# A change to a kernel

A Trainium2 kernel in raw Bass. Each change is traced through the code before it is run; then its result is given, and at the end why.

## The inputs

The reference program's inputs, by name, type and shape:

~~~text
L0_attn_x: float32 [2, 512, 256]
L0_attn_w_qkv: float32 [768, 256]
L0_attn_w_out: float32 [256, 256]
L0_ffn_Wg: float32 [16, 256]
L0_ffn_W1: float32 [16, 176, 256]
L0_ffn_W3: float32 [16, 176, 256]
L0_ffn_W2: float32 [16, 256, 176]
L0_ffn_Ws1: float32 [352, 256]
L0_ffn_Ws3: float32 [352, 256]
L0_ffn_Ws2: float32 [256, 352]
L0_c: float32 [2, 256]
L0_wmod: float32 [256, 1536]
L1_attn_Wq: float32 [256, 256]
L1_attn_bq: float32 [256]
L1_attn_Wk: float32 [16, 256]
L1_attn_bk: float32 [16]
L1_attn_Wv: float32 [16, 256]
L1_attn_bv: float32 [16]
L1_attn_Wo: float32 [256, 256]
L1_attn_bo: float32 [256]
L1_ffn_w12: float32 [8, 256, 256]
L1_ffn_w3: float32 [8, 256, 128]
L1_ffn_router_w: float32 [8, 256]
L1_ffn_expert_bias: float32 [8]
L1_ffn_sw1: float32 [1024, 256]
L1_ffn_sw2: float32 [1024, 256]
L1_ffn_sw3: float32 [256, 1024]
L1_c: float32 [2, 256]
L1_wmod: float32 [256, 1536]
~~~

## The kernel

This version passes the check below. Parts that the changes do not touch are left out, as marked.

~~~python
from contextlib import ExitStack
import numpy as np
import concourse.bass as bass
from concourse import mybir
F32 = mybir.dt.float32
F32R = mybir.dt.float32r
BF16 = mybir.dt.bfloat16
I32 = mybir.dt.int32
ACT = mybir.ActivationFunctionType
ALU = mybir.AluOpType
X = mybir.AxisListType.X
P = 128
B, S, D = 2, 512, 256
KC = D // P
NT = S // P
H, DH = 16, 16
UNITS = B * H
WIN = 64
KEYS0 = P + WIN
NEG = -2.0 ** 100
EPS = 1e-5
SCALE = DH ** -0.5
VW = 2 * DH
OC = H * VW // P
ROWS = 4 * DH
ROWSM = ROWS + 2
MAX_BANK = [4, 6]
Y1_BANK = 2
SHIFT_BANK = 5
LOGIT_BANK = 7
GATE_BANK = [(6, 7), (7, 6)]
SLOTS = 4
QUADS = UNITS // SLOTS
BQ = QUADS // B
# ... lines 35 to 39 left out
O_BANK = [[6, 7], [6, 6]]
Y0_BANK = [[4, 5], [7, 7]]
XT_BANK = [[(4, 5), (6, 7)], [(4, 5), (2, 3)], [(6, 7), (6, 7)], [(7, 0), (2, 3)]]
SPAN0 = NT * KEYS0
EXPERTS = [16, 8]
INTER = [176, 128]
SHARED = [352, 1024]
SHT = [-(-n // P) for n in SHARED]
TILES = [SHT[l] + EXPERTS[l] * INTER[l] // P for l in range(2)]
GR = 16
EG = P // GR
HALVES = [n // EG for n in EXPERTS]
TW = 2 * D + D
SELK = 32
TAIL = [3, 2]
EARLY = 3
EU = 2 * EARLY
CONSTS = 36
RSQRT_MAGIC = float(0x5F3759DF)
def build(nc, io, out):
    ctx = ExitStack()
    with ctx:
        def sb(name, shape, dt=F32):
            return ctx.enter_context(nc.sbuf_tensor(name, shape, dt))
        def sem(name):
            return ctx.enter_context(nc.semaphore(name))
        PS = ctx.enter_context(nc.psum_tensor("PS", [P, 8, 512], F32))
        q_scr = [nc.dram_tensor(f"q{l}_scr", [UNITS, ROWSM, S], F32, kind="Internal").ap() for l in range(2)]
        k0_scr = nc.dram_tensor("k0_scr", [UNITS, 2, DH, S], F32, kind="Internal").ap()
        k1_scr = nc.dram_tensor("k1_scr", [B, 2, DH, S], F32, kind="Internal").ap()
# ... lines 70 to 119 left out
        qk = [sb(f"qk_slot{s}", [P, 2 * S + WIN], F32R) for s in range(SLOTS)]
        k1 = sb("k1", [P, B, S], F32R)
        q_masked = sb("q_masked", [P, SLOTS * S], F32R)
        qm = [q_masked[:, s * S:(s + 1) * S] for s in range(SLOTS)]
        V = sb("V", [P, NT, UNITS, DH])
# ... lines 125 to 209 left out
        out_written = sem("out_written")
        at = []
        for l in range(2):
            at.append({n: sem(f"at{l}_{n}") for n in (
                "qk0", "qk1", "qk2", "qk3", "qm", "s", "mxd", "mt", "mhi", "mlo", "mw0", "mw1", "st", "p", "vs", "o", "oe",
                "rd", "on", "od", "oz", "oh", "ol")})
        ff = []
# ... lines 217 to 221 left out
        LOOPS = [(TILES[l] - TAIL[l]) // 2 for l in range(2)]
        SPANS = [[(2, LOOPS[0])], [(2, SHT[1] // 2), (SHT[1] // 2, LOOPS[1])]]
# ... lines 224 to 226 left out
        def apart(l, i):
            return isinstance(i, int) and (2 <= i < 4 or i > TILES[l] - TAIL[l])
        def weights(l, i, s):
            return fwE[i % 2] if apart(l, i) else fwR[s]
        def tail(l):
            n, first = TAIL[l], TILES[l] - TAIL[l]
            return [(2 * first + k, k // n, first + k % n) for k in range(2 * n)]
        def routed(l, p, s):
            return 2 * p + s >= SHT[l]
        block = ctx.enter_context(nc.Block())
        def store_maxima(eng, l, b):
            for part, done in ((0, "mhi"), (1, "mlo")):
                eng.wait_ge(at[l][done], b + 1)
                eng.dma_start(q_scr[l][b * H:(b + 1) * H, ROWS + part, :].rearrange("u (t q) -> u t q", q=P),
                              mxT[part][:, b, :].bitcast(F32)).then_inc(at[l][f"mw{b}"], 16)
        @block.sync
        def _(sp):
            def load(name, dst, src):
                sp.dma_start(dst, src).then_inc(loaded[name], 16)
# ... lines 246 to 272 left out
            def load_ffn(l, p, s, i):
                if not (isinstance(p, int) and p == 0):
                    sp.wait_ge(ff[l]["split"], 2 * p + s - 1)
                sp.dma_start(fw[s][:, :], io[f"ffn{l}"][bass.ds(i, 1), :, :].rearrange("a p n -> (a p) n"))\
                    .then_inc(ff[l][f"w{s}"], 16)
            def load_ffn_rest(l):
                with sp.Fori(2, TILES[l] // 2) as p:
                    for s in range(2):
                        load_ffn(l, p, s, 2 * p + s)
                if TILES[l] % 2:
                    load_ffn(l, TILES[l] // 2, 0, TILES[l] - 1)
# ... lines 284 to 298 left out
            def load_keys_major(l, u):
                s = u % SLOTS
                if u >= SLOTS:
                    sp.wait_ge(at[l]["st"], u - 3)
                sp.dma_start(qk[s][0:ROWSM, 0:S].bitcast(F32), q_scr[l][u, :, :]).then_inc(at[l][f"qk{s}"], 16)
                if l == 0:
                    rows = k0_scr[u, :, :, :].rearrange("r d t -> (r d) t")
                    for half in range(2):
                        sp.dma_start(qk[s][half * ROWS // 2:(half + 1) * ROWS // 2, S + WIN:].bitcast(F32), rows)\
                            .then_inc(at[l][f"qk{s}"], 16)
            def load_attention(l):
                for b in range(B):
                    sp.wait_ge(at[l][f"mw{b}"], 16 * 2)
                    for u in range(b * H, (b + 1) * H):
                        load_keys_major(l, u)
                        if u in (H + 5, H + 10):
                            s = (u - H) // 10
                            load_ffn(l, 1, s, 2 + s)
# ... lines 317 to 332 left out
            for b in range(B):
                for r in range(2):
                    sp.dma_start(k1[32 * r:32 * r + 32, b, :].bitcast(F32),
                                 k1_scr[b, :, :, :].rearrange("l r t -> (l r) t")).then_inc(k1_loaded, 16)
            sp.wait_ge(ff[0]["split"], TILES[0])
            for s in range(2):
                load_ffn(1, 0, s, s)
            store_maxima(sp, 1, 0)
            sp.wait_ge(at[0]["st"], UNITS)
            load_attention(1)
            load_ffn_rest(1)
# ... lines 344 to 350 left out
        @block.gpsimd
        def _(pool):
            order = [0]
            def then(ins):
                order[0] += 1
                ins.then_inc(pool_order, 1)
                pool.wait_ge(pool_order, order[0])
            for tile in [cparts[:, :, :, :], V1[:, :, :, :], zeroR[:, :].bitcast(F32), k1[:, :, :].bitcast(F32), zeroB[:, :]] \
                    + [t[:, :].bitcast(F32) for t in qk] + [t[:, :, :] for t in Vs]:
                nc.gpsimd.memset(tile, 0.0).then_inc(consts, 1)
            pool.wait_ge(loaded["ident"], 16)
            nc.gpsimd.tensor_copy(identB[:, :], ident[:, :]).then_inc(consts, 1)
            pool.wait_ge(loaded["mask"], 16)
            for to, (start, end) in ((0, (0, 2)), (2, (1, 3)), (4, (2, 5))):
                nc.gpsimd.tensor_copy(maskB[:, to * KEYS0:(to + end - start) * KEYS0],
                                      mask_raw[:, start * KEYS0:end * KEYS0]).then_inc(consts, 1)
            pool.wait_ge(loaded["csel"], 16)
            nc.gpsimd.tensor_copy(cselR[:, :, :].rearrange("p h q -> p (h q)"), csel_raw).then_inc(consts, 1)
            pool.wait_ge(consts, CONSTS - 14)
            for tile in [V1[:, :, :, DH:DH + 1]] + [t[:, :, DH:DH + 1] for t in Vs]:
                nc.gpsimd.memset(tile, 1.0).then_inc(consts, 1)
            for i, rows in enumerate([k1[ROWS:ROWSM, :, :]] + [t[ROWS:ROWSM, S + WIN:] for t in qk]):
                pool.wait_ge(consts, CONSTS - 5 + i)
                nc.gpsimd.memset(rows.bitcast(F32), 1.0).then_inc(consts, 1)
            pool.wait_ge(consts, CONSTS)
            for name, pair, raw in (("wout0", wout[0], w_flat[:, 0:OC, :]), ("wq1", wq1, w_flat[:, 0:KC, :]),
                                    ("wout1", wout[1], w_flat[:, 0:OC, :])):
                pool.wait_ge(loaded[name], 16)
                then(nc.gpsimd.tensor_copy(pair[0][:, :, :], raw))
                nc.gpsimd.tensor_tensor(pair[1][:, :, :], raw, pair[0][:, :, :].bitcast(F32), ALU.subtract)\
                    .then_inc(split, 1)
            def ge(s, value):
                if not (isinstance(value, int) and value <= 0):
                    pool.wait_ge(s, value)
            def take_values(g):
                if g >= 2:
                    pool.wait_ge(at[0]["o"], g - 1)
                for s in range(SLOTS):
                    nc.gpsimd.tensor_tensor(Vs[SLOTS * (g % 2) + s][:, :, 0:DH], V[:, :, SLOTS * g + s, :],
                                            zeroR[:, 0:NT * DH].bitcast(F32).rearrange("p (t d) -> p t d", d=DH), ALU.add)\
                        .then_inc(at[0]["vs"], 1)
            def out_low(l, g):
                pool.wait_ge(at[l]["oh"], g + 1)
                b, c = g // BQ, g % BQ
                nc.gpsimd.tensor_tensor(oT[b][1][:, c, :], oN, oT[b][0][:, c, :].bitcast(F32), ALU.subtract)\
                    .then_inc(at[l]["ol"], 1)
            def attention(l):
                if l == 0:
                    pool.wait_ge(v_taken, 2 * B)
                    take_values(0)
                for g in range(QUADS):
                    if l == 0 and g + 1 < QUADS:
                        take_values(g + 1)
                    out_low(l, g)
                    if g in (2, 3, QUADS - 2):
                        i = min(g - 2, 2)
                        weights_low(l, i, i % 2)
            def weights_low(l, i, s):
                f = ff[l]
                if isinstance(i, int) and i < 2:
                    pool.wait_ge(f[f"w{s}"], 16)
                    pool.wait_ge(f["hi_w"], i + 1)
                else:
                    pool.wait_ge(f["hi_w"], i + 1)
                w = weights(l, i, s)
                nc.gpsimd.tensor_tensor(w[1], fw[s][:, :], w[0].bitcast(F32), ALU.subtract)\
                    .then_inc(f["split"], 1)
            def early_unit(l, u, b):
                f = ff[l]
                pool.wait_ge(f["hi"], u + 1)
                nc.gpsimd.tensor_tensor(hidR[b][1], hid[b], hidR[b][0].bitcast(F32), ALU.subtract)\
                    .then_inc(f["early_lo"], 1)
            for l in range(2):
                attention(l)
                for u in range(EU):
                    early_unit(l, u, u % 2)
                    if u == EARLY - 1:
                        weights_low(l, EARLY, EARLY % 2)
                with pool.Fori(2, LOOPS[l]) as p:
                    for s in range(2):
                        weights_low(l, 2 * p + s, s)
                for i in range(2 * LOOPS[l], TILES[l]):
                    weights_low(l, i, i % 2)
        @block.tensor
        def _(pe):
            def ge(s, value):
                if not (isinstance(value, int) and value <= 0):
                    pe.wait_ge(s, value)
            PASSES = ((0, 0), (0, 1), (1, 0))
            def product(dst, left, right, chunks, **flags):
                n, total = 0, chunks * len(PASSES)
                for c in range(chunks):
                    for a, b in PASSES:
                        ins = nc.tensor.matmul(dst, left(a, c), right(b, c), start=n == 0, stop=n == total - 1)
                        n += 1
                return ins
            def shifts(l, j, bank):
                col = (0, 1, 3, 4)[j // 2] * D + (j % 2) * P
                for k in range(KC):
                    ins = nc.tensor.matmul(PS[:, bank, (l * 8 + j) * B:(l * 8 + j + 1) * B], wmod[l][:, k, col:col + P],
                                           sc[:, l, k, :], start=k == 0, stop=k == KC - 1)
                return ins
            pe.wait_ge(sc_done, 1)
            pe.wait_ge(loaded["wmod0a"], 16)
            for j in range(4):
                ins = shifts(0, j, 7)
            ins.then_inc(mod_ps, 1)
            def shifts_rest0():
                pe.wait_ge(loaded["wmod0b"], 16)
                pe.wait_ge(v_taken, 2 * B)
                for j in range(4, 8):
                    ins = shifts(0, j, SHIFT_BANK)
                ins.then_inc(mod_ps, 1)
            def shifts1():
                pe.wait_ge(loaded["wmod1"], 16)
                for j in range(8):
                    ins = shifts(1, j, 7)
                ins.then_inc(mod_ps, 1)
            def gates(l, which=(0, 1)):
                pe.wait_ge(scb_done, l + 1)
                if l == 0:
                    pe.wait_ge(loaded["wmod0b"], 16)
                    pe.wait_ge(v_taken, 2 * B)
                for g in which:
                    for b in range(B):
                        col = (2, 5)[g] * D
                        for k in range(KC):
                            ins = nc.tensor.matmul(PS[:, GATE_BANK[l][g], b * D:(b + 1) * D],
                                                   scb[:, k * B + b, :],
                                                   wmod[l][:, k, col:col + D], start=k == 0, stop=k == KC - 1)
                if 1 in which:
                    ins.then_inc(mod_ps, 1)
            def norm_transposes(n, batches=range(B)):
                for b in batches:
                    pe.wait_ge(xn_ready[b], n + 1)
                    if n == 0:
                        pe.wait_ge(loaded["ident"], 16)
                    if n == 2 and b == 0:
                        pe.wait_ge(shifts1_taken, 1)
                    if n == 2 and b == 1:
                        pe.wait_ge(h_ready[0], 2 * n + 2)
                    if n == 3 and b == 0:
                        pe.wait_ge(at[1]["p"], UNITS - 1)
                    if b == 1 and n < 2:
                        pe.wait_ge(modT_taken, (1, 2)[n])
                    for c in range(KC):
                        for t in range(NT):
                            ins = nc.tensor.transpose(PS[:, XT_BANK[n][b][c], t * P:(t + 1) * P],
                                                      xnb[1 - b if n == 2 else b][:, t, c * P:(c + 1) * P], ident[:, :])
                    ins.then_inc(xt_ready, 1)
            norm_transposes(0)
            BANK0 = ((0, 1, 2, 3, 4, 5), (5, 6, 7, 5, 6, 7))
            def project0(b, m):
                if m == 0:
                    pe.wait_ge(hl_ready, 2 * b + 2)
                    pe.wait_ge(wqkv_ready, 1)
                if b and m == 0:
                    pe.wait_ge(v_taken, 2)
                if b and m >= 3:
                    pe.wait_ge(q0F_ready, m - 2)
                bank = BANK0[b][m]
                if m < 4:
                    product(PS[:, bank, :], lambda a, c: wqkv[a][:, c, m * P:(m + 1) * P],
                            lambda a, c: hR[a][:, c, b, :], KC).then_inc(proj, 1)
                    return
                for j in range(2):
                    t = 2 * (m - 4) + j
                    ins = product(PS[:, bank, j * D:(j + 1) * D], lambda a, c: hR[a][:, c, b, t * P:(t + 1) * P],
                                  lambda a, c: wqkv[a][:, c, 2 * D:3 * D], KC)
                ins.then_inc(proj, 1)
            def project1(b, m):
                if m == 0:
                    pe.wait_ge(hl_ready, 2 * (4 + b) + 2)
                    pe.wait_ge(split, 2)
                if m >= 2:
                    pe.wait_ge(loaded["wkv1"], 16)
                    pe.wait_ge(h_ready[b], 2 * 2 + 2)
                if (b, m) == (0, 1):
                    pe.wait_ge(h_ready[1], 2 * 2 + 2)
                elif b and m != 1:
                    pe.wait_ge(qF_ready, {2: 3, 0: 3, 3: 5}[m])
                elif b:
                    pe.wait_ge(qF_ready, 4)
                bank = BANKS1[b][m]
                if m < 2:
                    ins = product(PS[:, bank, :], lambda a, c: wq1[a][:, c, m * P:(m + 1) * P],
                                  lambda a, c: hR[a][:, c, b, :], KC)
                elif m == 2:
                    for c in range(KC):
                        ins = nc.tensor.matmul(PS[:, bank, :], wkv1[:, c, 0:P], hF[:, c, b, :],
                                               start=c == 0, stop=c == KC - 1)
                else:
                    for t in range(NT):
                        for c in range(KC):
                            ins = nc.tensor.matmul(PS[:, bank, t * DH:(t + 1) * DH], hF[:, c, b, t * P:(t + 1) * P],
                                                   wkv1[:, c, P:], start=c == 0, stop=c == KC - 1)
                ins.then_inc(proj, 1)
            def filler(count, bank):
                for _ in range(count):
                    nc.tensor.matmul(PS[:, bank, :], zeroB[:, :], maskB[:, 0:S], start=True, stop=True)
            def scores(l, g, s, b):
                a = at[l]
                u = 4 * g + s
                ge(a["qm"], u + 1)
                if l == 0:
                    k = qkR[0][:, bass.ds(2 + (g - BQ * b) // 2, 1), :].rearrange("p m t -> p (m t)")
                    for t in range(NT):
                        bank, col = 2 * (s % 2) + t // 2, (t % 2) * KEYS0
                        if t % 2 == 0:
                            ge(a["mxd"], 2 * (u - 2) + t // 2 + 1)
                            nc.tensor.matmul(PS[:, bank, 0:2 * KEYS0], identB[:, :], mask0[t // 2], start=True, stop=True)
                        before = WIN * (t > 0)
                        ins = nc.tensor.matmul(PS[:, bank, col + WIN - before:col + KEYS0], qm[s][:, t * P:(t + 1) * P],
                                               k[:, t * P - before:(t + 1) * P], start=False, stop=True,
                                               skip_group_check=True)
                        if t % 2:
                            ins.then_inc(a["s"], 1)
                    return
                ge(a["mxd"], 3 * (u - 1))
                first = 3 * (s % 2)
                def products(qt):
                    bank, col = BANK1[qt]
                    nc.tensor.matmul(PS[:, first + bank, col:col + WIDTH1[qt]], qm[s][:, qt * P:(qt + 1) * P],
                                     q1R[b][0][:, 2, 0:WIDTH1[qt]], start=col == 0, stop=True, skip_group_check=col > 0)
                def masked(qt):
                    bank, col = BANK1[qt]
                    return nc.tensor.matmul(PS[:, first + bank, col + qt * P:col + WIDTH1[qt]], identB[:, :],
                                            mask1[:, 0:WIDTH1[qt] - qt * P], start=False, stop=True, skip_group_check=True)
                products(0)
                products(1)
                masked(0)
                masked(1).then_inc(a["s"], 1)
                products(2)
                products(3)
                masked(2).then_inc(a["s"], 1)
                masked(3).then_inc(a["s"], 1)
            def max_rows(l, b):
                a = at[l]
                pe.wait_ge(a["mxd"], (2, 3)[l] * H * (b + 1))
                if b:
                    pe.wait_ge(a["mlo"], 1)
                nc.tensor.transpose(PS[0:H * NT, MAX_BANK[l], 0:P], nmx[:, b * H * NT:(b + 1) * H * NT], ident[:, :])\
                    .then_inc(a["mt"], 1)
            def local_maxima(beside):
                pe.wait_ge(consts, CONSTS)
                pe.wait_ge(qlo, 4)
                for b in range(B):
                    if b:
                        pe.wait_ge(v_taken, 2)
                        filler(8, 4)
                    pe.wait_ge(qhi, (4, 6)[b])
                    for s in range(SLOTS):
                        scores(0, BQ * b, s, b)
                        for work in beside[b][s]:
                            work()
                    if b:
                        max_rows(0, 0)
                        pe.wait_ge(qhi, 4 * B)
                    with pe.Fori(BQ * b + 1, BQ * (b + 1)) as g:
                        for s in range(SLOTS):
                            scores(0, g, s, b)
                max_rows(0, 1)
            def causal_maxima():
                later = {1: (0, 1), 3: (1, 2), 5: (1, 0), 7: (1, 1), 9: (1, 3)}
                project1(0, 2)
                pe.wait_ge(y_gated, 2 * B * 2)
                project1(0, 3)
                project1(0, 0)
                filler(6, 3)
                norm_transposes(2, (1,))
                filler(6, 3)
                pe.wait_ge(qhi, 4 * B + 2)
                for i in range(H):
                    if i == 1:
                        pe.wait_ge(v1_taken, 1)
                    elif i == 8:
                        pe.wait_ge(qhi, 4 * B + 3)
                    scores(1, i // SLOTS, i % SLOTS, 0)
                    if i in later:
                        project1(*later[i])
                pe.wait_ge(qhi, 4 * B + 6)
                pe.wait_ge(v1_taken, 2)
                for s in range(SLOTS):
                    scores(1, BQ, s, 1)
                    if s % 2:
                        gates(1, (s // 2,))
                pe.wait_ge(gate_taken, 4)
                max_rows(1, 0)
                with pe.Fori(BQ + 1, 2 * BQ) as g:
                    for s in range(SLOTS):
                        scores(1, g, s, 1)
                filler(7, 7)
                max_rows(1, 1)
            def keys_major(l, u):
                a = at[l]
                s, b = u % SLOTS, u // H
                pe.wait_ge(a[f"qk{s}"], (48, 16)[l] * (u // SLOTS + 1))
                if u >= 2:
                    pe.wait_ge(a["p"], u - 1)
                if l == 0:
                    for kb in range(NT):
                        bank, col = 2 * (s % 2) + kb // 2, (kb % 2) * KEYS0
                        if kb % 2 == 0:
                            nc.tensor.matmul(PS[:, bank, 0:2 * KEYS0], identB[:, :], mask0T, start=True, stop=True)
                        ins = nc.tensor.matmul(PS[:, bank, col:col + KEYS0], qk[s][:, S + WIN + kb * P:S + WIN + (kb + 1) * P],
                                               qk[s][:, kb * P:kb * P + KEYS0], start=False, stop=True,
                                               skip_group_check=True)
                    ins.then_inc(a["st"], 1)
                    return
                first = 3 * (s % 2)
                for kb in (0, 1, 2, 3):
                    n = (NT - kb) * P
                    bank, col = first + START1[kb] // S, START1[kb] % S
                    nc.tensor.matmul(PS[:, bank, col:col + n], k1[:, b, kb * P:(kb + 1) * P], qk[s][:, kb * P:S],
                                     start=col == 0, stop=True, skip_group_check=col > 0)
                for bank in (0, 2):
                    nc.tensor.matmul(PS[:, first + bank, 0:P], identB[:, :], mask1T, start=False, stop=True,
                                     skip_group_check=True)
                both = PS[:, first + 1, :].rearrange("p (k q) -> p k q", q=P)[:, 0:NT:NT - 1, :]
                nc.tensor.matmul(both, identB[:, :], mask1T.unsqueeze(1).to_broadcast([P, 2, P]), start=False, stop=True,
                                 skip_group_check=True).then_inc(a["st"], 1)
            def values(l, g, blocks):
                a = at[l]
                if blocks[0] == 0:
                    ge(a["oe"], g - (1, 0)[l])
                    if l == 0:
                        pe.wait_ge(a["vs"], SLOTS * (g + 1))
                    pe.wait_ge(a["p"], SLOTS * (g + 1))
                for kb in blocks:
                    for s in range(SLOTS):
                        slot = SLOTS * (g % 2) + s
                        if l == 0:
                            col, n = kb * KEYS0, min(KEYS0, S - kb * P)
                            v = Vs[slot][:, kb, :]
                        else:
                            col, n = START1[kb], S - kb * P
                            v = V1[:, kb, g // BQ, :]
                        ins = nc.tensor.matmul(PS[s * VW:(s + 1) * VW, O_BANK[l][g % 2], kb * P:kb * P + n], v,
                                               probs[l][slot][:, col:col + n],
                                               start=kb == 0, stop=kb == NT - 1, skip_group_check=True,
                                               tile_position=(0, s * VW))
                if blocks[-1] == NT - 1:
                    ins.then_inc(a["o"], 1)
            def project_out(l, b, chunks, first, tiles=range(NT)):
                for t in tiles:
                    bank = Y1_BANK + t // 2 if b else Y0_BANK[l][t // 2]
                    dst = PS[:, bank, (t % 2) * D:(t % 2 + 1) * D]
                    for c in chunks:
                        for i, (a, w) in enumerate(PASSES):
                            start = first and c == chunks[0] and i == 0
                            ins = nc.tensor.matmul(dst, oT[b][a][:, c, t * P:(t + 1) * P], wout[l][w][:, c, :],
                                                   start=start, stop=c == OC - 1 and i == len(PASSES) - 1,
                                                   skip_group_check=not first)
                    if t % 2 and chunks[-1] == OC - 1:
                        ins.then_inc(y_ps, 1)
            def values_pass(l):
                if l == 0:
                    shifts_rest0()
                    gates(0)
                else:
                    filler(10, 7)
                for s in range(2):
                    keys_major(l, s)
                pe.wait_ge(at[l]["mlo"], B)
                if l == 0:
                    pe.wait_ge(gate_taken, 2)
                for s in range(2, SLOTS):
                    keys_major(l, s)
                for g in range(1, QUADS):
                    keys_major(l, SLOTS * g)
                    keys_major(l, SLOTS * g + 1)
                    values(l, g - 1, (0,))
                    keys_major(l, SLOTS * g + 2)
                    if l and g == BQ + 2:
                        pe.wait_ge(y_gated, 4 * B + 1)
                        project_out(l, 0, range(OC), True, (2, 3))
                    values(l, g - 1, (1,))
                    keys_major(l, SLOTS * g + 3)
                    if g == BQ + 1:
                        pe.wait_ge(split, (1, 3)[l])
                        pe.wait_ge(at[l]["ol"], BQ)
                        project_out(l, 0, range(OC), True, (range(NT), (0, 1))[l])
                    values(l, g - 1, (2, 3))
                norm_transposes(2 * l + 1, (0,))
                values(l, QUADS - 1, range(NT))
            def next0(*ms):
                return [lambda m=m: project0(1, m) for m in ms]
            for m in range(6):
                project0(0, m)
            local_maxima(([next0(m) for m in range(4)], [next0(4), [], next0(5), []]))
            values_pass(0)
            def out_projection(l):
                zero(Y1_BANK, Y1_BANK + 1)
                pe.wait_ge(at[l]["ol"], QUADS - 1)
                project_out(l, 1, range(OC - 1), False)
                pe.wait_ge(at[l]["ol"], QUADS)
                project_out(l, 1, range(OC - 1, OC), False)
            def logits(l, b):
                E = EXPERTS[l]
                pe.wait_ge(loaded[f"wg{l}"], 16)
                pe.wait_ge(h_ready[b], 2 * (2 * l + 1) + 2)
                for t in range(NT):
                    for c in range(KC):
                        ins = nc.tensor.matmul(PS[:, LOGIT_BANK, (b * NT + t) * E:(b * NT + t + 1) * E],
                                               hF[:, c, b, t * P:(t + 1) * P], wg[l][:, c, :],
                                               start=c == 0, stop=c == KC - 1)
                if b:
                    ins.then_inc(lg_ps, 1)
            def combine_rows(l):
                pe.wait_ge(cp_ready, l + 1)
                for b in range(B):
                    for t in range(NT):
                        ins = nc.tensor.transpose(PS[0:SELK, 6 + b, t * P:(t + 1) * P], cparts[:, b, t, :], ident[:, :])
                    ins.then_inc(cT_ps, 1)
            def combine_table(l, h):
                for b in range(B):
                    if h == 0:
                        pe.wait_ge(cT_ready, 2 * l + 2)
                    else:
                        pe.wait_ge(cB_ready, b + 1)
                    nc.tensor.matmul(PS[:, 6 + b, :], cselR[:, h, :], cT[:, b, :], start=True, stop=True)\
                        .then_inc(cB_ps, 1)
            def zero(*banks):
                for bank in banks:
                    nc.tensor.matmul(PS[:, bank, :], zeroB[:, :], maskB[:, 0:S], start=True, stop=True)
            def ffn(l):
                f = ff[l]
                n = 2 * l + 1
                def down(u, b, w):
                    if isinstance(u, int) and u < EU:
                        ge(f["early_lo"], u + 1)
                    else:
                        ge(f["lo"], u + 1 - EU)
                    for t in range(NT):
                        for i, (a, v) in enumerate(PASSES):
                            ins = nc.tensor.matmul(PS[:, 2 * b + t // 2, (t % 2) * D:(t % 2 + 1) * D],
                                                   hidR[u % 2 if isinstance(u, int) else b][a][:, t * P:(t + 1) * P],
                                                   w[v][:, 2 * D:], start=False, stop=True, skip_group_check=True)
                    ins.then_inc(f["w2"], 1)
                def up(u, b, w, tile, halves=(0, 1)):
                    ge(f["split"], tile + 1)
                    for i in halves:
                        if i == 0:
                            ge(f["silu"], u)
                        elif isinstance(u, int) and u <= EU:
                            ge(f["early_hid"], u)
                        else:
                            ge(f["gu"], u - EU)
                        product(PS[:, 4 + i, :], lambda a, c: w[a][:, i * D + c * P:i * D + (c + 1) * P],
                                lambda a, c: hR[a][:, c, b, :], KC).then_inc(f[("g", "u")[i]], 1)
                def early_up(u, halves=(0, 1)):
                    i = u % EARLY
                    up(u, u // EARLY, weights(l, i, i % 2), i, halves)
                def early_down(u):
                    i = u % EARLY
                    down(u, u // EARLY, weights(l, i, i % 2))
                def pair(p, last=fwR[1]):
                    for s in range(2):
                        u = 4 * p + 2 * s
                        w = fwR[s]
                        up(u, 0, w, 2 * p + s)
                        down(u - 1, 1, last if s == 0 else fwR[0])
                        up(u + 1, 1, w, 2 * p + s)
                        down(u, 0, w)
# ... lines 815 to 867 left out
        def _(act):
            def ge(s, value):
                if not (isinstance(value, int) and value <= 0):
                    act.wait_ge(s, value)
            act.wait_ge(loaded["ct"], 16)
            nc.scalar.activation(sc[:, :, :, :], ct[:, :, :, :], ACT.Silu).then_inc(sc_done, 1)
            def gates(l):
                act.wait_ge(mod_ps, (3, 5)[l])
                for g in range(2):
                    nc.scalar.activation(gate[:, l, g, :, :].rearrange("p b d -> p (b d)"), PS[:, GATE_BANK[l][g], :],
                                         ACT.Copy, scale=2.0).then_inc(gate_taken, 1)
            def normalise(n, b=1):
                act.wait_ge(rs_ready, n + 1)
                to = xnb[1 - b if n == 2 else b]
                for t in range(NT):
                    ins = nc.scalar.activation(to[:, t, :], x[:, b, t, :], ACT.Identity, bias=nm[:, b, t:t + 1],
                                               scale=rs[:, b, t:t + 1])
                ins.then_inc(xn_ready[b], 1)
            def modulate(n, b):
                l, j = n // 2, 4 * (n % 2)
                act.wait_ge(xt_ready, 2 * n + b + 1)
                act.wait_ge(modT_taken, (1, 2, 4, 4)[n])
                for c in range(KC):
                    nc.scalar.activation(hF[:, c, b, :], PS[:, XT_BANK[n][b][c], :], ACT.Identity,
                                         bias=modT[:, l, j + c, b:b + 1], scale=modT[:, l, j + 2 + c, b:b + 1])\
                        .then_inc(h_ready[b], 1)
            def h_high(n, b):
                for c in range(KC):
                    act.wait_ge(h_ready[b], 2 * n + c + 1)
                    nc.scalar.activation(hR[0][:, c, b, :], hF[:, c, b, :], ACT.Copy).then_inc(hi_ready, 1)
            def norm(n):
                normalise(n)
                h_high(n, 0)
                modulate(n, 1)
                h_high(n, 1)
# ... lines 903 to 905 left out
            def mask_q(l, b, g, s):
                a = at[l]
                u = 4 * g + s
                ge(a["s"], (2, 3)[l] * (u - 3))
                head = g - BQ * b
                rows = (q1R[b] if l else qkR)[0]
                nc.scalar.activation(qm[s][:, :], rows[:, bass.ds(head // 2, 1), :].rearrange("p m t -> p (m t)").bitcast(F32),
                                     ACT.Copy, scale=headmask[:, bass.ds(4 * head + s, 1)]).then_inc(a["qm"], 1)
            def mask_first(l, b):
                act.wait_ge(qhi, 4 * b + 2)
                act.wait_ge(loaded["headmask"], 16)
                for s in range(SLOTS):
                    mask_q(l, b, BQ * b, s)
            def mask_rest(l, b):
                with act.Fori(BQ * b + 1, BQ * (b + 1)) as g:
                    for s in range(SLOTS):
                        mask_q(l, b, g, s)
            def max_high(l, b):
                a = at[l]
                act.wait_ge(a["mt"], b + 1)
                nc.scalar.activation(mxT[0][:, b, :], PS[0:H * NT, MAX_BANK[l], 0:P], ACT.Copy).then_inc(a["mhi"], 1)
                if b:
                    store_maxima(act, l, b)
            def take_v(b):
                for i in range(2):
                    act.wait_ge(proj, 6 * b + 4 + i + 1)
                    for j in range(2):
                        ins = nc.scalar.activation(
                            V[:, 2 * i + j, b * H:(b + 1) * H, 0:DH],
                            PS[:, 4 + 2 * b + i, j * D:(j + 1) * D].rearrange("p (h d) -> p h d", d=DH), ACT.Copy)
                    ins.then_inc(v_taken, 1)
# ... lines 937 to 945 left out
            mask_rest(0, 0)
            act.wait_ge(at[0]["s"], 2 * H)
            def q0_high(ms):
                for m in ms:
                    act.wait_ge(scr0_written[m], 16 * (4, 2)[m // 2])
                    act.wait_ge(q0F_ready, m + 1)
                    nc.scalar.activation(qkR[0][:, m, :], q0F[:, m, :], ACT.Copy).then_inc(qhi, 1)
# ... lines 953 to 959 left out
            def exponentials(l, u):
                a = at[l]
                g, h, slot = u // SLOTS, u % 2, u % (2 * SLOTS)
                if g >= 2 and u % SLOTS == 0:
# ... lines 964 to 973 left out
            def attention(l):
                if l == 0:
                    gates(0)
                    act.wait_ge(split, 3)
                for u in range(UNITS):
                    exponentials(l, u)
                    if u in (2 * SLOTS - 1, 3 * SLOTS - 1, 7 * SLOTS - 2):
                        i = u // SLOTS - 1 if u < 4 * SLOTS else 2
                        weights_high(l, i // 2, i % 2)
            def take_rows(l):
                for b in range(B):
                    act.wait_ge(cT_ps, 2 * l + b + 1)
                    nc.scalar.activation(cT[:, b, :], PS[0:SELK, 6 + b, :], ACT.Copy).then_inc(cT_ready, 1)
            def take_table(l):
                for i in range(HALVES[l] * B):
                    act.wait_ge(cB_ps, l * HALVES[0] * B + i + 1)
                    nc.scalar.activation(cB[i % B][i // B], PS[:, 6 + i % B, :], ACT.Copy).then_inc(cB_ready, 1)
# ... lines 991 to 1005 left out
            def router(l):
                if l == 0:
                    act.wait_ge(z_ready, 1)
                    nc.scalar.activation(ez[:, :, :], lg[:, :, :], ACT.Exp).then_inc(ez_ready, 1)
                    nc.scalar.activation(table_in[:, :], ct[:, 0, 0, 0:1], ACT.Silu)
                    return
                act.wait_ge(lg_ps, 2)
                nc.scalar.activation(ez[:, :, 0:EXPERTS[1]],
                                     PS[:, LOGIT_BANK, 0:B * NT * EXPERTS[1]].rearrange("p (t e) -> p t e", e=EXPERTS[1]),
                                     ACT.Sigmoid).then_inc(ez_ready, 1)
                nc.scalar.activation(table_in[:, :], ct[:, 0, 0, 0:1], ACT.Silu)
            def ffn(l):
                f = ff[l]
                n = 2 * l + 1
                def silu(u, b):
                    ge(f["g"], u + 1)
                    nc.scalar.activation(gact[b], PS[:, 4, :], ACT.Silu).then_inc(f["silu"], 1)
                def high(u, b):
                    ge(f["w2"], u - 1)
                    nc.scalar.activation(hidR[b][0], hid[b], ACT.Copy).then_inc(f["hi"], 1)
                def early_silu(u):
                    ge(f["early_hid"], u - 1)
                    silu(u, u % 2)
                def early_high(u):
                    ge(f["early_hid"], u + 1)
                    high(u, u % 2)
                def unit_silu(u, b):
                    if isinstance(u, int) and u < EU + B:
                        ge(f["early_hid"], u - 1)
                    else:
                        ge(f["gu"], u - 1 - EU)
                    silu(u, b)
                def unit_high(u, b, routed):
                    if routed:
                        ge(f["hid"], u + 1 - 2 * SHT[l])
                    else:
                        ge(f["gu"], u + 1 - EU)
                    high(u, b)
                def unit(u, b, routed):
                    unit_silu(u, b)
                    unit_high(u, b, routed)
                def pair(p, following, kind=None, beside=None):
                    for s in range(2):
                        for b in range(B):
                            unit(4 * p + 2 * s + b, b, routed(l, p if kind is None else kind, s))
                            if b == 0 and (s == 0 or following):
                                weights_high(l, p + s, 1 - s)
                            if b == 0 and s == 1 and beside:
                                weights_high(l, beside // 2, beside % 2)
# ... lines 1055 to 1079 left out
                for start, end in SPANS[l]:
                    with act.Fori(start, end - (end == LOOPS[l])) as p:
                        pair(p, True, start)
                units = tail(l)
                first = units[0][2]
                pair(LOOPS[l] - 1, True, None, first + 1)
                for u, b, i in units[:-1]:
                    unit(u, u % 2, True)
                    if u == units[0][0] and TAIL[l] > 2:
                        weights_high(l, (first + 2) // 2, (first + 2) % 2)
                u = units[-1][0]
                unit_silu(u, u % 2)
                if l == 0:
                    normalise(2, 0)
                unit_high(u, u % 2, True)
                if l == 0:
                    modulate(2, 0)
                    h_high(2, 0)
            def attention_and_ffn(l):
                attention(l)
                modulate(2 * l + 1, 0)
                h_high(2 * l + 1, 0)
                ffn(l)
# ... lines 1103 to 1107 left out
            def take_q1(b, m):
                i = ORDER1Q.index(m)
                act.wait_ge(proj, 6 * B + PROJECTED1.index((b, m)) + 1)
                if b:
                    act.wait_ge(qlo, 4 * B + i + 1)
                bank = BANKS1[b][m]
                bias, scale = (bqs[:, m:m + 1], SCALE) if m < KC else (bk[:, :], 1.0)
                nc.scalar.activation(qF[:, m, :], PS[:, bank, :], ACT.Identity, bias=bias, scale=scale).then_inc(qF_ready, 1)
                act.wait_ge(qF_ready, 3 * b + i + 1)
                nc.scalar.activation(q1R[b][0][:, m, :], qF[:, m, :], ACT.Copy).then_inc(qhi, 1)
# ... lines 1118 to 1140 left out
        def _(dve):
            order = [0]
            def then(ins):
                order[0] += 1
                ins.then_inc(dve_order, 1)
                dve.wait_ge(dve_order, order[0])
            def ge(s, value):
                if not (isinstance(value, int) and value <= 0):
                    dve.wait_ge(s, value)
            tt, ts, stt = nc.vector.tensor_tensor, nc.vector.tensor_scalar, nc.vector.scalar_tensor_tensor
            dve.wait_ge(sc_done, 1)
            def spread_silu(l):
                nc.vector.tensor_copy(scb[:, :, :], sc[:, l, :, :].rearrange("p k b -> p (k b)").unsqueeze(2)
                                      .to_broadcast([P, KC * B, P])).then_inc(scb_done, 1)
            def statistics(b, tiles):
                for t in tiles:
                    ins = nc.vector.bn_stats(stats[:, b, t, :], x[:, b, t, :])
                ins.then_inc(stats_done, 1)
                def aggregate(count):
                    dve.wait_ge(stats_done, count)
                    for t in tiles:
                        ins = nc.vector.bn_aggr(mv[:, b, t, :], stats[:, b, t, :])
                    ins.then_inc(mv_done, 1)
                return aggregate
            def norm_scales(n, bs):
                dve.wait_ge(mv_done, B + 2 * B * (n - 1) + 2 * bs.stop if n else B)
                v, r, w = ve[:, bs, :], rs[:, bs, :], nt_[:, bs, :]
                then(ts(v, mv[:, bs, :, 1], EPS, None, ALU.add))
                then(ts(r.bitcast(I32), v.bitcast(I32), 1, None, ALU.logical_shift_right))
                then(ts(r.bitcast(I32), r.bitcast(I32), -1.0, RSQRT_MAGIC, ALU.mult, ALU.add))
                for _ in range(3):
                    then(tt(w, r, r, ALU.mult))
                    then(stt(w, w, -0.5, v, ALU.mult, ALU.mult))
                    then(stt(r, w, 1.5, r, ALU.add, ALU.mult))
                if bs.stop == B - (n == 2):
                    stt(nm[:, bs, :], mv[:, bs, :, 0], -1.0, r, ALU.mult, ALU.mult).then_inc(rs_ready, 1)
            def normalise(n, b=0):
                for t in range(NT):
                    ins = ts(xnb[0][:, t, :], x[:, b, t, :], mv[:, b, t, 0:1], rs[:, b, t:t + 1], ALU.subtract, ALU.mult)
                ins.then_inc(xn_ready[b], 1)
            def h_low(n, b):
                for c in range(KC):
                    dve.wait_ge(hi_ready, 2 * (2 * n + b) + c + 1)
                    tt(hR[1][:, c, b, :], hF[:, c, b, :], hR[0][:, c, b, :].bitcast(F32), ALU.subtract)\
                        .then_inc(hl_ready, 1)
# ... lines 1186 to 1200 left out
            def first_modulation():
                dve.wait_ge(mod_ps, 1)
                then(nc.vector.tensor_copy(flatT[:, 0:4 * B], PS[:, 7, 0:4 * B]))
                scales = modT[:, 0, 2:4, :]
                ts(scales, scales, 1.0, None, ALU.add).then_inc(modT_taken, 1)
                dve.wait_ge(modT_taken, 1)
            def modulation_rest0():
                dve.wait_ge(mod_ps, 2)
                then(nc.vector.tensor_copy(flatT[:, 4 * B:8 * B], PS[:, SHIFT_BANK, 4 * B:8 * B]))
                scales = modT[:, 0, 6:8, :]
                ts(scales, scales, 1.0, None, ALU.add).then_inc(modT_taken, 1)
                dve.wait_ge(modT_taken, 2)
            def modulation1():
                dve.wait_ge(shifts1_taken, 1)
                for j in (2, 6):
                    scales = modT[:, 1, j:j + 2, :]
                    ts(scales, scales, 1.0, None, ALU.add).then_inc(modT_taken, 1)
                dve.wait_ge(modT_taken, 4)
            def gate_steps(l):
                g = gate[:, l, :, :, :].rearrange("p g b d -> p (g b d)")
                dve.wait_ge(gate_taken, 2 * (l + 1))
                then(ts(gsign, g, 0.0, 0.5, ALU.is_ge, ALU.subtract))
                then(stt(g, g, -1.0, g, ALU.mult, ALU.max))
                then(stt(g, g, 0.5, gsign, ALU.max, ALU.mult))
# ... lines 1225 to 1228 left out
            def maxima(l, g, s):
                a = at[l]
                u = 4 * g + s
                h = s % 2
                if l == 0:
                    for i in range(2):
                        ge(a["s"], 2 * u + i + 1)
                        nc.vector.tensor_reduce(nmx[:, bass.ds(NT * u + 2 * i, 2)],
                                                PS[:, 2 * h + i, 0:2 * KEYS0].rearrange("p (t k) -> p t k", k=KEYS0),
                                                X, ALU.max, negate=True).then_inc(a["mxd"], 1)
                    return
                for bank, qt, k, w in ((0, 0, 2, 2 * P), (1, 2, 1, 3 * P), (2, 3, 1, 4 * P)):
                    ge(a["s"], 3 * u + bank + 1)
                    nc.vector.tensor_reduce(nmx[:, bass.ds(NT * u + qt, k)],
                                            PS[:, 3 * h + bank, 0:k * w].rearrange("p (t k) -> p t k", k=w),
                                            X, ALU.max, negate=True).then_inc(a["mxd"], 1)
            def max_low(l, b):
                a = at[l]
                dve.wait_ge(a["mhi"], b + 1)
                tt(mxT[1][:, b, :], PS[0:H * NT, MAX_BANK[l], 0:P], mxT[0][:, b, :].bitcast(F32), ALU.subtract)\
                    .then_inc(a["mlo"], 1)
            def outputs(l, g):
                a = at[l]
                blocks = oF.rearrange("p (j c) -> p j c", c=VW)
                dve.wait_ge(a["o"], g + 1)
# ... lines 1254 to 1267 left out
            def maxima_first(l, b):
                for s in range(SLOTS):
                    maxima(l, BQ * b, s)
            def maxima_rest(l, b):
                with dve.Fori(BQ * b + 1, BQ * (b + 1)) as g:
                    for s in range(SLOTS):
                        maxima(l, g, s)
# ... lines 1275 to 1292 left out
            def gate_and_add(l, which, b, i, bank):
                k = 2 * B * (2 * l + which) + 2 * b + i
                y = PS[:, bank, :].rearrange("p (t d) -> p t d", d=D)
                tmp = ytmp[1 - b if which else b][:, 2 * i:2 * i + 2, :]
                tt(tmp, y, gate[:, l, which, b, :].unsqueeze(1).to_broadcast([P, 2, D]), ALU.mult).then_inc(y_gated, 1)
                dve.wait_ge(y_gated, k + 1)
                tt(x[:, b, 2 * i:2 * i + 2, :], x[:, b, 2 * i:2 * i + 2, :], tmp, ALU.add).then_inc(x_new, 1)
                if l and which:
                    return None
                dve.wait_ge(x_new, k + 1)
                aggregate = statistics(b, (2 * i, 2 * i + 1))
                return lambda: aggregate(B + k + 1)
            def add_output_bias():
                dve.wait_ge(loaded["bo"], 16)
                gated_bias = ytmp[0][:, 0:B, :]
                then(tt(gated_bias, gate[:, 1, 0, :, :], bo[:, :].unsqueeze(1).to_broadcast([P, B, D]), ALU.mult))
                for b in range(B):
                    ins = tt(x[:, b, :, :], x[:, b, :, :], gated_bias[:, b, :].unsqueeze(1).to_broadcast([P, NT, D]), ALU.add)
                then(ins)
# ... lines 1312 to 1339 left out
            def early_product(l, u):
                f = ff[l]
                ge(f["early_lo"], u - 1)
                dve.wait_ge(f["silu"], u + 1)
                dve.wait_ge(f["u"], u + 1)
                tt(hid[u % 2], gact[u % 2], PS[:, 5, :], ALU.mult).then_inc(f["early_hid"], 1)
# ... lines 1346 to 1358 left out
            def combine_parts(c, E):
                rows = cparts[:, :, :, :].rearrange("p b t k -> p (b t) k")
                then(nc.vector.tensor_copy(cR[:, :, 0:E], c))
                hi = cR[:, :, 0:E].bitcast(F32)
                nc.vector.tensor_copy(rows[:, :, 0:E], hi)
                tt(rows[:, :, 16:16 + E], c, hi, ALU.subtract).then_inc(cp_ready, 1)
            def router0():
                E, G, T = EXPERTS[0], 4, B * NT
# ... lines 1367 to 1397 left out
            def router1():
                E, T = EXPERTS[1], B * NT
# ... lines 1400 to 1415 left out
                def unit_hid(u, buf, b, half):
                    if isinstance(u, int) and u < EU + B:
                        dve.wait_ge(f["early_lo"], u - 1)
                    ge(f["silu"], u + 1)
                    ge(f["u"], u + 1)
                    tt(hid[buf] if half is None else gu[buf], gact[buf], PS[:, 5, :], ALU.mult).then_inc(f["gu"], 1)
                    if half is not None:
                        ge(f["gu"], u + 1 - EU)
                        tt(hid[buf], gu[buf], cB[b][half], ALU.mult).then_inc(f["hid"], 1)
                def unit_low(u, buf):
                    ge(f["hi"], u + 1)
                    tt(hidR[buf][1], hid[buf], hidR[buf][0].bitcast(F32), ALU.subtract).then_inc(f["lo"], 1)
                def unit(u, buf, b, half):
                    unit_hid(u, buf, b, half)
                    unit_low(u, buf)
                def pair(p, kind):
                    for s in range(2):
                        half = (s + SHT[l]) % HALVES[l] if routed(l, kind, s) else None
                        for b in range(B):
                            unit(4 * p + 2 * s + b, b, b, half)
# ... lines 1436 to 1444 left out
                def half_out(b, i):
                    dve.wait_ge(f["w2"], 2 * TILES[l] - TAIL[l] * (1 - b))
                    return gate_and_add(l, 1, b, i, 2 * b + i)
                def last_unit(k, part):
                    u, b, i = tail(l)[k]
                    if part == 0:
                        unit_hid(u, u % 2, b, (i - SHT[l]) % HALVES[l])
                    else:
                        unit_low(u, u % 2)
# ... lines 1454 to 1484 left out
            def q1_low(b, m):
                dve.wait_ge(qhi, 4 * B + 3 * b + ORDER1Q.index(m) + 1)
                tt(q1R[b][1][:, m, :], qF[:, m, :], q1R[b][0][:, m, :].bitcast(F32), ALU.subtract).then_inc(qlo, 1)
            def take_v1(b):
                dve.wait_ge(proj, 6 * B + PROJECTED1.index((b, 3)) + 1)
                tt(V1[:, :, b, 0:DH], PS[:, BANKS1[b][3], 0:NT * DH].rearrange("p (t d) -> p t d", d=DH),
                   bv[:, :].unsqueeze(1).to_broadcast([P, NT, DH]), ALU.add).then_inc(v1_taken, 1)
# ... lines 1492 to 1525 left out
def chunked_T(w):
    return np.ascontiguousarray(w.T.reshape(KC, P, w.shape[0]))
def by_output_rows(w):
    w = np.pad(w.T.reshape(H, DH, D), ((0, 0), (0, VW - DH), (0, 0)))
    return np.ascontiguousarray(w.reshape(OC, P, D))
def ffn_tiles(l, routed, shared):
    tiles = []
    for r, sh in zip(routed, shared):
        sh = np.pad(sh, ((0, SHT[l] * P - sh.shape[0]), (0, 0)))
        r = r.reshape(HALVES[l], EG, INTER[l] // GR, GR, D).transpose(2, 0, 1, 3, 4).reshape(-1, D)
        tiles.append(np.concatenate([sh, r], 0).reshape(TILES[l], P, D))
    up = [w.transpose(0, 2, 1).reshape(TILES[l], KC, P, P).transpose(0, 2, 1, 3).reshape(TILES[l], P, D) for w in tiles[:2]]
    return np.ascontiguousarray(np.concatenate(up + [tiles[2]], 2))
def kernel(**inputs):
# ... lines 1540 to 1543 left out
    arrays = {
# ... lines 1545 to 1550 left out
        "wkv1": chunked_T(np.concatenate([np.tile(i["L1_attn_Wk"], (P // DH, 1)), i["L1_attn_Wv"]], 0)),
        "wout1": by_output_rows(i["L1_attn_Wo"]),
        "wg0": chunked_T(i["L0_ffn_Wg"]), "wg1": chunked_T(i["L1_ffn_router_w"]),
        "bq": np.ascontiguousarray(i["L1_attn_bq"].reshape(KC, P).T), "bk": np.tile(i["L1_attn_bk"], P // DH).reshape(P, 1),
# ... lines 1555 to 1563 left out
    io = {k: nc.dram_tensor(f"in_{k}", v.shape, F32, kind="ExternalInput").ap() for k, v in arrays.items()}
    out = nc.dram_tensor("out", (B * S, D), F32, kind="ExternalOutput").ap()
# ... lines 1566 to 1569 left out
~~~

## The check

Each version is built for the chip and then run in the instruction-level simulator with its race detector on. The run must end, and the outputs must be finite and agree with the reference within bounds. A version can fail by a data race, a semaphore race, a deadlock, NaN or inf, wrong values, a read of memory that it has not written, or a refusal by the build. The simulator fills memory that was never written with NaN and refuses most reads of bytes that still belong to an earlier tile.

## Change 1, to the kernel above

~~~diff
--- before.py
+++ after.py
@@ -548,6 +548,9 @@
             def filler(count, bank):
                 for _ in range(count):
                     nc.tensor.matmul(PS[:, bank, :], zeroB[:, :], maskB[:, 0:S], start=True, stop=True)
+                if bank == 7 and count == 10:
+                    nc.tensor.matmul(PS[:, 6, :], k1[0:50, 0, 0:P], k1[0:50, 0, :], start=True, stop=True, tile_position=(0, 0))
+                    nc.tensor.matmul(PS[:, 7, :], k1[64:114, 0, 0:P], k1[64:114, 0, :], start=True, stop=True, tile_position=(64, 0))
             def scores(l, g, s, b):
                 a = at[l]
                 u = 4 * g + s
~~~

### Trace

1. The single hunk extends `filler` with a branch for `bank == 7 and count == 10`. It adds two PE matmuls.
   - The first writes `PS[:, 6, :]` from `k1[0:50, 0, ...]` at tile position (0, 0).
   - The second writes `PS[:, 7, :]` from `k1[64:114, 0, ...]` at tile position (64, 0).
   - No semaphore, wait or increment is added. Banks 6 and 7 and the `k1` tile are touched.

2. Which calls reach the branch? The printed calls are `filler(8, 4)`, `filler(6, 3)` twice, `filler(7, 7)` and `filler(10, 7)`. Only the last matches, in `values_pass(l)` under `else`, so it runs once, for l = 1. After it come `keys_major(1, 0)`, `keys_major(1, 1)` and only then `pe.wait_ge(at[l]["mlo"], B)`.

3. Operand legality. `k1` is `[P, B, S]` F32R, so the stationary operand is 50 x 128 and the moving one 50 x 512. Each output is 128 x 512 fp32, exactly one 2 KiB bank. The operands start at partitions 0 and 64, which match the row positions given, and the outputs start at partition 0, which matches column 0. The Trainium skill asks for positions at 0/32/64/96 that agree with the operands' start partitions, and both do. Fifty rows fit between 64 and 128. No printed line shows a refusal for K = 50; the builder's own rounding is not visible.

4. Are the `k1` bytes written? Pool does `memset(k1[:, :, :], 0.0)` over all 128 partitions, then sets rows 64:66 to 1.0. PE waits `consts, CONSTS` in `local_maxima`, before this point. Rows 0:64 come from the SP loads that increment `k1_loaded`. `keys_major(1, 0)` reads the same rows shortly afterwards, with only `qk0` waited in between. The PE wait on `k1_loaded` is not in the printed code; it may lie in the omitted lines 815 to 867, so whether the added read comes after it cannot be settled here. Never-written bytes are ruled out by the memset.

5. Do the two new matmuls collide with each other or with the fillers? They use different row positions but different banks, 6 and 7. The tenth filler uses K = 128 and thus all row groups, including those at 64, and writes bank 7. The second new matmul shares its rows with that filler, so they are not disjoint row tiles running side by side. The following `keys_major(1, 0)` writes banks 0 to 2 and `keys_major(1, 1)` banks 3 to 5. Nothing collides inside PE.

6. Who last used bank 7? `GATE_BANK[1] = (7, 6)` puts gate products in 7 and 6, and ACT reads them. `causal_maxima` waits `gate_taken, 4` before `max_rows(1, 0)`, so those reads are finished. Bank 7 was already the filler's target, so the second matmul adds no new bank there.

7. Who last used bank 6? `MAX_BANK = [4, 6]`, so `max_rows(1, b)` transposes into `PS[0:64, 6, 0:P]` and increments `mt`.
   - The end of `causal_maxima` is `filler(7, 7)` then `max_rows(1, 1)`, which raises `mt` to 2.
   - ACT: `max_high` waits `mt >= 2`, reads `PS[0:H * NT, MAX_BANK[l], 0:P]` in bank 6, and increments `mhi`.
   - DVE: `max_low` waits `mhi >= 2`, reads the same bank 6 region, and increments `mlo` to 2.

   Question: does PE wait for these readers before the new write to bank 6? Inside `values_pass(1)` the sequence is ten fillers into bank 7, the new write to bank 6, two `keys_major` calls, and then the wait for `mlo >= 2`. That wait protects the old first bank 6 writer, `values(1, 0, ...)` with `O_BANK[1] = [6, 6]`, but the new matmul precedes it. `max_rows(1, 1)` itself waits `mlo >= 1`, which covers only batch 0.

8. Could an omitted wait help? The call site between `causal_maxima` and `values_pass(1)` is in omitted lines. A `k1_loaded` wait there would order DMA data, not the ACT and DVE reads. The later printed `mlo, B` wait would be redundant if an earlier one existed, so none is assumed. The ten fillers take time, but time is not an order.

9. Consequence. The matmul covers all 128 partitions and all 512 columns of bank 6, including partitions 0:64, columns 0:128, which ACT and DVE read. The Trainium skill's PSUM page says PE writes against ACT or DVE reads of one bank and quadrant need a semaphore, since the hardware does not arbitrate. If the write landed early, `mxT` for batch 1 would hold `k1` products instead of row maxima.

10. Weighing: the unordered write to bank 6 against `max_high(1, 1)` and `max_low(1, 1)` exists on every schedule the printed waits allow. Wrong maxima are only a possible sequel, dependent on timing. A builder refusal of 50-row tiles is a smaller possibility. The forecast is a data race on PSUM bank 6.

Verdict before the run: it fails with a data race (chance of passing: 4 in 100).

### Result

The version failed with a data race.

~~~text
PsumBankConflict: PSUM bank conflict (core 0): Activation READ(PS) and the earlier PE WRITE(PS) both use PSUM bank 6, partitions 0-31, and nothing orders them: the earlier instruction is PE instruction #2384 and engine Activation is only synchronized with PE instructions through #2373.
Prior Instruction I-2746 :  PE Matmult out=[dt.float32@PS_set+3072:[[4096, 128], [1, 512]]] in=[dt.float32r@k1_set:[[1024, 50], [1, 512]], dt.float32r@k1_set:[[1024, 50], [1, 128]]] start_tensor_calc=True stop_tensor_calc=True tile_size=(64, 128) tile_position=(0, 0) 
Current Instruction I-4621 : ACT Activation wait:S[at1_mt]>=2 out=[dt.float32r@mxT_hi_set+128:[[256, 64], [1, 128]]] in=[dt.float32@PS_set+3072:[[4096, 64], [1, 128]], 0, 1, 0] func=ActivationFunctionType.Copy  update:S[at1_mhi]++1
~~~

## Trying a fix

Step 7 found it: PE #2384, the added K = 50 matmul at `tile_position=(0, 0)`, writes bank 6, which ACT's `max_high(1, 1)` then reads after `at1_mt` >= 2, ordered only up to PE #2373. A repair needs `at1_mlo` >= 2 before that write, covering both readers.

~~~diff
--- before.py
+++ after.py
@@ -550,4 +550,5 @@
                     nc.tensor.matmul(PS[:, bank, :], zeroB[:, :], maskB[:, 0:S], start=True, stop=True)
                 if bank == 7 and count == 10:
+                    pe.wait_ge(at[1]["mlo"], B)
                     nc.tensor.matmul(PS[:, 6, :], k1[0:50, 0, 0:P], k1[0:50, 0, :], start=True, stop=True, tile_position=(0, 0))
                     nc.tensor.matmul(PS[:, 7, :], k1[64:114, 0, 0:P], k1[64:114, 0, :], start=True, stop=True, tile_position=(64, 0))
~~~

`max_low` increments `mlo` after its own read and waits for `mhi`, so a count of 2 puts ACT's and DVE's reads before the write. `max_rows(1, 1)` precedes the new wait. The wait now also precedes `keys_major(1, 0)` and `keys_major(1, 1)`; a deadlock would need a left-out line that makes the maxima wait for their scores, which is unlikely. A missing `k1_loaded` order could still show, but the original key products need it too. Chance of passing: 88 in 100.

The patched version passed the check.

The run confirms that waiting for `at[1]["mlo"]` to reach `B` closes the bank 6 conflict and brings no deadlock; the patched version was not run on a chip. The patch cures the fault and keeps both added matmuls. It gives up the overlap of PE's `keys_major(1, 0)` and `keys_major(1, 1)` with the readers of the maxima. Placed after the existing `mlo` wait that follows those two calls, the added matmuls should need no new wait for bank 6 (not run). The forecast's view that the maxima do not wait for those scores rested on left-out lines.

## Why change 1 failed

The deciding rule, from the Trainium skill's PSUM page, is that two engines on one bank and quadrant need a semaphore order, reads included. Before the change, the existing `pe.wait_ge(at[l]["mlo"], B)` stood ahead of the next write to bank 6, `values(1, 0, ...)`, and nothing between `max_rows(1, 1)` and that wait wrote the bank. A chip would be exposed too: `PSUM_COLLISION` or overwritten maxima (not run).

The trace in hindsight. The forecast was right, and step 7 decided it. Step 8 rested on left-out lines for the call site, and its conclusion holds because the message says of the write and the ACT read that nothing orders them, so no wait in those lines does. The builder doubt of steps 3 and 10 is settled: the message shows the 50-row matmul built. The `k1_loaded` doubt of step 4 is settled for the simulator only: the patched version passed with the added `k1` reads, and its new wait is on `mlo`, raised by DVE, not on `k1_loaded`. Step 10's wrong maxima remain not run.

To carry over. When a matmul is added ahead of an existing wait, find the last reads and writes of its PSUM bank and quadrants on ACT and DVE and check that a PE wait covering them comes before the new write, not after it.
